# A change to a kernel

A Trainium2 kernel in raw Bass. Each change is traced through the code before it is run; then its result is given, and at the end why.

## The inputs

From the reference program:

~~~python
kernel_name = 'mk_perceiver_d1_seqx_r2_d00bf1'
~~~

The reference program's inputs, by name, type and shape:

~~~text
x: float32 [1, 512, 512]
ctx_1024: float32 [1, 8192, 512]
L0_xattn_Wq: float32 [512, 512]
L0_xattn_bq: float32 [512]
L0_xattn_Wk: float32 [512, 512]
L0_xattn_bk: float32 [512]
L0_xattn_Wv: float32 [512, 512]
L0_xattn_bv: float32 [512]
L0_xattn_Wo: float32 [512, 512]
L0_xattn_bo: float32 [512]
L0_attn_W_Q: float32 [512, 512]
L0_attn_W_K: float32 [512, 512]
L0_attn_W_V: float32 [512, 512]
L0_attn_W_O: float32 [512, 512]
L0_attn_q_ln_w: float32 [32]
L0_attn_q_ln_b: float32 [32]
L0_attn_k_ln_w: float32 [32]
L0_attn_k_ln_b: float32 [32]
L0_attn_sparse_W_V: float32 [16, 32, 128]
L0_attn_sparse_W_O: float32 [16, 128, 32]
L0_ffn_Wg: float32 [512, 8]
L0_ffn_W1: float32 [8, 512, 1024]
L0_ffn_b1: float32 [8, 1024]
L0_ffn_W2: float32 [8, 1024, 512]
L0_ffn_b2: float32 [8, 512]
~~~

## The kernel

This version passes the check below. Parts that the changes do not touch are left out, as marked.

~~~python
from contextlib import ExitStack
import concourse.bass as bass
from concourse import mybir
F32 = mybir.dt.float32
F32R = mybir.dt.float32r
BF16 = mybir.dt.bfloat16
U32 = mybir.dt.uint32
ALU = mybir.AluOpType
ACT = mybir.ActivationFunctionType
AX = mybir.AxisListType
P = 128
D = 512
DC = D // P
N = 512
NT = N // P
M = 8192
CH = 512
NCH = M // CH
KT = CH // P
H = 16
HD = D // H
HG = P // HD
G = H // HG
# ... lines 24 to 27 left out
E = 8
FF = 1024
FC = FF // P
NEG = -3.0e38
STK = 3 * HD
SPILL = 7
AHEAD = 3
XIN = 4
# ... lines 36 to 47 left out
def allocators(nc, stack, tag):
    def sb(name, shape, dt=F32):
        return stack.enter_context(nc.sbuf_tensor(f"{tag}_{name}", shape, dt))
    def pb(name, shape, dt=F32):
        return stack.enter_context(nc.psum_tensor(f"{tag}_{name}", shape, dt))
    def sem(name):
        return stack.enter_context(nc.semaphore(f"{tag}_{name}"))
    return sb, pb, sem
def split_product(pe, out, a, b, last=True, first=True):
# ... lines 57 to 61 left out
        mm = pe.matmul(out, al, bh, start=False, stop=(last and i == n - 1))
# ... lines 63 to 72 left out
def prepare(nc, c):
    c.spent = []
    with ExitStack() as stack:
        sb, pb, _ = allocators(nc, stack, "prep")
        def sem(name):
            c.spent.append(nc.alloc_semaphore(name=f"prep_{name}"))
            return c.spent[-1]
# ... lines 80 to 86 left out
        tp = [pb(f"tp{i}", [P, N]) for i in range(2)]
        qp = [pb(f"qp{i}", [P, N]) for i in range(2)]
        x_in, wq_in, wk_in, wv_in, small_in = (sem(n) for n in ("x_in", "wq_in", "wk_in", "wv_in", "small_in"))
        s_const, s_ident = sem("const"), sem("ident")
        s_stats, s_var, s_std, s_rstd, s_h = sem("stats"), sem("var"), sem("std"), sem("rstd"), sem("h")
        s_tp, s_hT, s_q, s_qT, s_qhi, s_qlo, s_whi, s_wlo = (
            sem(n) for n in ("tp", "hT", "q", "qT", "qhi", "qlo", "whi", "wlo"))
# ... lines 94 to 107 left out
        def _(pool):
            pool.memset(c.ident[:, :], 0.0).then_inc(s_ident, 1)
            pool.wait_ge(s_ident, 1)
            pool.affine_select(out=c.ident[:, :], in_=c.ident[:, :], compare_op=ALU.not_equal, fill=1.0,
                               base=0, pattern=[[-1, P]], channel_multiplier=1).then_inc(s_ident, 1)
# ... lines 113 to 141 left out
        def _(dve):
# ... lines 143 to 145 left out
            dve.tensor_tensor(c.wk_lo[:, :, :], w_raw["wk"][:, :, :], f32(c.wk_hi[:, :, :]), ALU.subtract).then_inc(s_wlo, 1)
            for g in range(G):
# ... lines 148 to 150 left out
                dve.tensor_tensor(c.q_lo[:, g, :], h[:, g, :], f32(c.q_hi[:, g, :]), ALU.subtract).then_inc(s_qlo, 1)
            for g in range(G):
                dve.wait_ge(c.k_hi_done, g + 1)
                dve.scalar_tensor_tensor(out=c.k_lo[:, g, :], in0=c.proj[g % 2][:, :], scalar=c.bk[:, g:g + 1],
                                         in1=f32(c.k_hi[0][:, g, :]), op0=ALU.add, op1=ALU.subtract).then_inc(c.k_lo_done, 1)
        @block.tensor
        def _(pe):
            pe.wait_ge(s_ident, 2)
            pe.wait_ge(s_h, NT)
            for k in range(DC):
# ... lines 161 to 164 left out
                mm.then_inc(s_tp, 1)
# ... lines 166 to 182 left out
def layer_norm(dve, x, h, stats, mv, std, rstd, s_stats, s_var, s_std, s_rstd, s_h):
# ... lines 184 to 189 left out
    dve.tensor_scalar(std[:, :], mv[:, :, 1], EPS, None, ALU.add).then_inc(s_var, 1)
# ... lines 191 to 193 left out
    for t in range(NT):
        dve.tensor_scalar(h[:, t, :], x[:, t, :], mv[:, t, 0:1], rstd[:, t:t + 1],
                          ALU.subtract, ALU.mult).then_inc(s_h, 1)
def project_context(nc, c):
    STEPS = BLOCKS * PER_BLOCK
    AHEAD = 4
# ... lines 200 to 205 left out
    def part_at(i):
        if i + AHEAD < BUSY:
            return i + AHEAD
        later = i + AHEAD - BUSY
        p = BUSY + later // 2
        return p if later % 2 == 0 and p < 2 * (4 * len(ITEMS) - FIRST) else None
    def finished(i):
# ... lines 213 to 219 stand in the diff
        v = sb("v", [P, G, KT, P])
        size = sb("size", [P, ABS, 2 * CH])
        best = sb("best", [P, H * NT, BLOCKS])
        dif = pb("dif", [P, 2 * CH])
        tot = [pb(f"tot{i}", [P, 2 * CH]) for i in range(2)]
        s_out, k_hi_done, k_lo_done = c.s_out, c.k_hi_done, c.k_lo_done
        v_done, s_pair, s_dif, s_size, s_tot, s_max, s_best, s_stack = (
            sem(n) for n in ("v_done", "pair", "dif", "size", "tot", "max", "best", "stack"))
        k_hi_out = [[sem(f"k_hi_out{b}{w}") for w in range(2)] for b in range(2)]
# ... lines 229 to 234 stand in the diff
            return m, r // (2 * NT), r // 2 % NT, r % 2
        @block.sync
        def _(sp):
            def load(i):
                sp.wait_ge(c.s_lo, i - 1)
                sp.dma_start(c.raw[i % 2][:, :, :], c.dram["ctx"][ITEMS[i][1]]).then_inc(c.ctx_in[i % 2], 16)
# ... lines 241 to 269 left out
        def _(pool):
            def pairs(m):
# ... lines 272 to 275 left out
                pool.tensor_tensor(k_sum[m % 2][:, :, :], even, odd, ALU.add).then_inc(s_pair, 1)
                pool.tensor_tensor(k_dif[m % 2][:, :, :], even, odd, ALU.subtract).then_inc(s_pair, 1)
# ... lines 278 to 284 left out
        def _(pe):
# ... lines 286 to 306 left out
            def scores(i, out, keys, done):
                m, g, t, half = place(i)
# ... lines 309 to 334 left out
        def _(act):
            def evacuate(o):
                kind, n = ITEMS[o // 4]
                at, bank = o % 4, proj[o % 2][:, :]
# ... lines 339 to 358 left out
        def _(dve):
# ... lines 360 to 370 left out
            for i in range(STEPS):
                m, g, t, half = place(i)
# ... lines 373 to 384 left out
def stack_copies(engine, stacks, part, place, s_copy):
    for j in range(HG):
# ... lines 387 to 389 left out
        elif engine.engine == mybir.EngineType.Activation:
            engine.activation(dst, src, ACT.Copy).then_inc(s_copy, 1)
        else:
            engine.tensor_copy(dst, src).then_inc(s_copy, 1)
def maximum_rows(nc, block, c, sem, best, shift, shift_hi, rows, s_row):
    s_set, s_turned = sem("set"), sem("turned")
    @block.vector
    def _(dve):
        flat = best[:, :, :].rearrange("p h t -> p (h t)")
        parts = shift[:, MROW:].rearrange("p (i two) -> p i two", two=2)
        dve.memset(shift[:, 0:MROW], 0.0).then_inc(s_set, 1)
        dve.tensor_scalar(shift_hi[:, :], flat, -1.0, None, ALU.mult).then_inc(s_set, 1)
        dve.wait_ge(s_set, 2)
        dve.tensor_copy(parts[:, :, 0], f32(shift_hi[:, :])).then_inc(s_set, 1)
        dve.scalar_tensor_tensor(out=parts[:, :, 1], in0=flat, scalar=-1.0, in1=f32(shift_hi[:, :]),
                                 op0=ALU.mult, op1=ALU.subtract).then_inc(s_set, 1)
# ... lines 406 to 409 left out
    def _(act):
        for h in range(1, H, 2):
            act.wait_ge(s_turned, h + 1)
            act.activation(c.stacks[MROW:MROW + 2, h, :], rows[h % 4][MROW:MROW + 2, :], ACT.Copy).then_inc(s_row[1], 1)
    @block.tensor
    def _(pe):
        pe.wait_ge(s_set, 4)
# ... lines 417 to 423 left out
        for half in range(2):
            pe.wait_ge(s_row[half], H // 2)
def attend_context(nc, c):
    CHUNKS = 3
    BODY = CHUNKS * KT
    TILES = NCH * KT
# ... lines 430 to 437 left out
    with ExitStack() as stack:
        sb, pb, sem = allocators(nc, stack, "att")
# ... lines 440 to 447 left out
        k_in = [sem(f"k_in{b}") for b in range(CHUNKS)]
        v_in = [sem(f"v_in{b}") for b in range(CHUNKS)]
        s_ones, s_sc, s_exp, s_pv, s_add, s_sum, s_whole = (
            sem(n) for n in ("ones", "sc", "exp", "pv", "add", "sum", "whole"))
        s_rs, s_norm, s_out = sem("rs"), sem("norm"), sem("out")
# ... lines 453 to 458 stand in the diff
        @block.gpsimd
        def _(pool):
            for b in range(CHUNKS):
                pool.memset(f32(kst[b][MROW:MROW + 2, :, :]), 1.0).then_inc(s_ones, 1)
        @block.sync
        def _(sp):
            def load(g, i, m):
# ... lines 466 to 469 left out
                for row, part in ((0, 0), (1, 1), (2, 0)):
                    sp.dma_start(f32(kst[b][HD * row:HD * row + HD, :, :]),
                                 c.k_dram[chunk, g, part].rearrange("(j d) k -> d j k", j=HG)).then_inc(k_in[b], 16)
# ... lines 473 to 475 left out
            for g in range(G):
                for m in range(CHUNKS):
                    load(g, 0, m)
                if g == 0:
                    sp.dma_start(c.woT[:, :, :], c.dram["WoT"].rearrange("(k p) o -> p k o", p=P)).then_inc(c.wo_in, 16)
# ... lines 481 to 487 left out
        def _(pe):
            pe.wait_ge(s_ones, CHUNKS)
            def scores(g, i, pair):
# ... lines 491 to 495 left out
                if place >= PAIRS or not isinstance(i, int):
                    pe.wait_ge(s_exp, place + 2 * BODY * i - PAIRS + 1)
# ... lines 498 to 503 left out
            def weighted(g, i, u, first=False):
# ... lines 505 to 507 left out
                pe.wait_ge(s_exp, 2 * (T + BODY * i) + 2)
# ... lines 509 to 520 left out
            def step(g, i, us, before):
                for u in us:
                    for s in range(2):
                        pair = 2 * u + PAIRS + s
                        if not (g == G - 1 and pair >= 2 * TILES):
                            scores(g, i, pair)
                    first = isinstance(i, int) and u == 0
                    if first and g:
                        pe.wait_ge(s_whole, g)
                    weighted(g, i, u, first)
                    if u % UNIT == 1 and (u > 1 or before):
                        if u > 1:
                            if isinstance(i, int) and u < BODY and g:
                                pe.wait_ge(s_rs, g)
                            sums(g, i, u // UNIT - 1)
                        else:
                            sums(*before)
# ... lines 538 to 569 left out
        def _(dve):
            def add(g, i, u):
# ... lines 572 to 608 left out
def add_and_normalise(nc, c, name, srcT, w, w_in, hT, bias=None, h=None):
    with ExitStack() as stack:
        sb, pb, sem = allocators(nc, stack, name)
# ... lines 612 to 617 left out
        tp = pb("tp", [P, DC, N])
        s_mm, s_x, s_stats, s_var, s_std, s_h, s_tp, s_hT = (
            sem(n) for n in ("mm", "x", "stats", "var", "std", "h", "tp", "hT"))
        block = stack.enter_context(nc.Block())
        @block.tensor
        def _(pe):
            pe.wait_ge(w_in, 16)
# ... lines 625 to 635 left out
            mm.then_inc(s_tp, 1)
        @block.vector
        def _(dve):
            for t in range(NT):
                dve.wait_ge(s_mm, t + 1)
                dve.tensor_tensor(c.x[:, t, :], acc[t][:, :], c.x[:, t, :], ALU.add).then_inc(s_x, 1)
                dve.wait_ge(s_x, t + 1)
# ... lines 643 to 646 left out
                dve.tensor_scalar(std[:, t:t + 1], mv[:, t, 1:2], EPS, None, ALU.add).then_inc(s_var, 1)
            for t in range(NT):
# ... lines 649 to 651 left out
                dve.tensor_scalar(h[:, t, :], c.x[:, t, :], mv[:, t, 0:1], rstd[:, t:t + 1],
                                  ALU.subtract, ALU.mult).then_inc(s_h, 1)
            for k in range(DC // 2):
                dve.wait_ge(s_tp, 1)
                dve.tensor_copy(hT[:, k, :], tp[:, k, :]).then_inc(s_h, 1)
            dve.wait_ge(s_h, NT + DC // 2)
        @block.scalar
        def _(act):
# ... lines 660 to 662 left out
            act.wait_ge(s_tp, 1)
            for k in range(DC // 2, DC):
                act.activation(hT[:, k, :], tp[:, k, :], ACT.Copy).then_inc(s_hT, 1)
            act.wait_ge(s_hT, DC // 2)
def load_self_weights(sp, c):
    for w, name, s_in in ((c.swqT, "sWqT", c.sq_in), (c.swkT, "sWkT", c.sk_in),
                          (c.swvT, "sWvT", c.sv_in), (c.swoT, "sWoT", c.so_in)):
        sp.dma_start(w[:, :, :], c.dram[name].rearrange("(k p) o -> p k o", p=P)).then_inc(s_in, 16)
    for j in range(HG):
        sp.dma_start(c.aff[HD * j:HD * j + HD, :], c.dram["affine"]).then_inc(c.aff_in, 16)
def self_projections(nc, c):
    with ExitStack() as stack:
        sb, pb, sem = allocators(nc, stack, "sp")
        total = sb("total", [P, NT * H])
        mean = sb("mean", [P, NT * H])
        spread = sb("spread", [P, NT * H])
        std = sb("std", [P, NT * H])
        rstd = sb("rstd", [P, NT * H])
        cen = sb("cen", [P, NT, D])
        nrm = sb("nrm", [P, NT, D])
        full = sb("full", [P, G, N])
        hi = sb("hi", [P, G, N], F32R)
        lo = sb("lo", [P, G, N], F32R)
        queries = pb("queries", [P, NT, D])
        keys = pb("keys", [P, NT, D])
        turned = queries[:, :, :]
        s_raw, s_cen, s_sq, s_var, s_std, s_nrm, s_tp, s_full, s_hi, s_lo, s_v, s_val, s_ones = (
            sem(n) for n in ("raw", "cen", "sq", "var", "std", "nrm", "tp", "full", "hi", "lo", "v", "val", "ones"))
        s_copy_act, s_copy_dve, s_copy_dma = sem("copy_act"), sem("copy_dve"), sem("copy_dma")
        s_step = sem("step")
        block = stack.enter_context(nc.Block())
        KINDS = ((c.stacks, 1, 2, 0), (c.skst, 2, 1, 2))
        def heads(ap):
            return ap.rearrange("p t (h d) -> p (t h) d", d=HD)
        def wide(ap):
            return ap[:, :].unsqueeze(2).broadcast_to([P, NT * H, HD])
        @block.sync
        def _(sp):
            for n, (stacks, second_hi, _, _) in enumerate(KINDS):
# ... lines 702 to 705 left out
        def _(pe):
# ... lines 707 to 711 left out
            def turn(n):
                pe.wait_ge(s_nrm, n + 1)
                if n:
                    pe.wait_ge(s_full, G)
                for g in range(G):
                    for t in range(NT):
                        mm = pe.transpose(turned[:, g, t * P:(t + 1) * P], nrm[:, t, g * P:(g + 1) * P], c.ident[:, :])
                    mm.then_inc(s_tp, 1)
# ... lines 720 to 735 left out
        def _(dve):
            steps = 0
            def step(instruction):
                nonlocal steps
                steps += 1
                instruction.then_inc(s_step, 1)
                dve.wait_ge(s_step, steps)
            def centre(n, raw):
# ... lines 744 to 748 left out
                dve.tensor_tensor(heads(cen[:, :, :]), heads(raw[:, :, :]), wide(mean), ALU.subtract).then_inc(s_cen, 1)
            def normalise(n):
                dve.wait_ge(s_sq, n + 1)
                step(dve.tensor_reduce(spread[:, :], heads(nrm[:, :, :]), AX.X, ALU.add))
                dve.tensor_scalar(std[:, :], spread[:, :], 1.0 / HD, EPS, ALU.mult, ALU.add).then_inc(s_var, 1)
                dve.wait_ge(s_std, n + 1)
                step(dve.reciprocal(rstd[:, :], std[:, :]))
                dve.tensor_tensor(heads(nrm[:, :, :]), heads(cen[:, :, :]), wide(rstd), ALU.mult).then_inc(s_nrm, 1)
            def split(n):
# ... lines 758 to 761 left out
                for g in range(G):
                    dve.wait_ge(s_full, G * n + g + 1)
                    dve.tensor_copy(hi[:, g, :], full[:, g, :]).then_inc(s_hi, 1)
# ... lines 765 to 776 left out
        def _(act):
# ... lines 778 to 785 left out
            def affine(n):
# ... lines 787 to 789 left out
                for g in range(G):
                    act.wait_ge(s_tp, G * n + g + 1)
                    act.activation(full[:, g, :], turned[:, g, :], ACT.Identity, scale=c.aff[:, col:col + 1],
                                   bias=c.aff[:, col + 1:col + 2]).then_inc(s_full, 1)
# ... lines 794 to 818 left out
def self_attend(nc, c):
    STEPS = HG * NT
    LEAD = STEPS + NT
    with ExitStack() as stack:
        sb, pb, sem = allocators(nc, stack, "sa")
# ... lines 824 to 827 left out
        full = [pb(f"full{i}", [P, N]) for i in range(2)]
# ... lines 829 to 832 left out
        s_full, s_max, s_set, s_hi, s_parts, s_t, s_row, s_sc, s_exp, s_pv, s_rs, s_out = (
            sem(n) for n in ("full", "max", "set", "hi", "parts", "t", "row", "sc", "exp", "pv", "rs", "out"))
        block = stack.enter_context(nc.Block())
        @block.tensor
        def _(pe):
# ... lines 838 to 843 left out
            def turn(h):
# ... lines 845 to 902 left out
        def _(dve):
            parts = shift[:, MROW:].rearrange("p (i two) -> p i two", two=2)
            dve.memset(shift[:, 0:MROW], 0.0).then_inc(s_set, 1)
            def normalise(g):
# ... lines 907 to 911 left out
                dve.tensor_tensor(c.aoT[:, g, :], o[:, :], rs[:, :], ALU.mult).then_inc(s_out, 1)
            for h in range(H):
                for i in range(NT * h, NT * h + NT):
                    dve.wait_ge(s_full, i + 1)
                    dve.tensor_reduce(c.neg[:, h, i % NT:i % NT + 1], full[i % 2][:, :], AX.X, ALU.max).then_inc(s_max, 1)
# ... lines 917 to 919 left out
                dve.tensor_scalar(shift_hi[:, at], best, -1.0, None, ALU.mult).then_inc(s_hi, 1)
                dve.wait_ge(s_hi, h + 1)
                dve.tensor_copy(parts[:, at, 0], f32(shift_hi[:, at])).then_inc(s_parts, 1)
                dve.scalar_tensor_tensor(out=parts[:, at, 1], in0=best, scalar=-1.0, in1=f32(shift_hi[:, at]),
                                         op0=ALU.mult, op1=ALU.subtract).then_inc(s_parts, 1)
# ... lines 925 to 929 left out
def sparse_mix(nc, c):
    with ExitStack() as stack:
        sb, pb, sem = allocators(nc, stack, "mix")
        wv = c.w1[AHEAD - 1][:, 0:H * TOPM // FF, :].rearrange("p k (h m) -> p (k h) m", m=TOPM)
        wo = c.w2[AHEAD - 1][:, 0:HD * TOPM // D, :].rearrange("p k (d m) -> p (k d) m", m=TOPM)
        blank = sb("blank", [P, D])
# ... lines 936 to 945 left out
        yp = [pb(f"yp{g}", [P, N]) for g in range(G)]
        w_in, s_zero, s_vm, s_om, s_bv, s_bo, s_zp, s_z, s_zs, s_y, s_yT = (
            sem(n) for n in ("w_in", "zero", "vm", "om", "bv", "bo", "zp", "z", "zs", "y", "yT"))
        s_top, s_left, s_flat_act, s_flat_dve = sem("top"), sem("left"), sem("flat_act"), sem("flat_dve")
        s_blank, s_wiped = sem("blank"), sem("wiped")
# ... lines 951 to 957 left out
        def _(sp):
            for j in range(HG):
                sp.dma_start(wv[HD * j:HD * j + HD, :, :], c.dram["spVT"]).then_inc(w_in, 16)
            for j in range(2 * HG):
                sp.dma_start(wo[H * j:H * j + H, :, :], c.dram["spOT"]).then_inc(w_in, 16)
            for e in range(AHEAD):
                if e == AHEAD - 1:
                    sp.wait_ge(s_vm, 1)
                    sp.wait_ge(s_om, 1)
                sp.dma_start(c.w1[e][:, :, :], c.dram["W1"][e].rearrange("(k p) f -> p k f", p=P)).then_inc(c.in1[e], 16)
                sp.dma_start(c.w2[e][:, :, :], c.dram["W2"][e].rearrange("(k p) d -> p k d", p=P)).then_inc(c.in2[e], 16)
# ... lines 969 to 975 stand in the diff
            pool.memset(blank[:, :], 0.0).then_inc(s_blank, 1)
            pool.wait_ge(s_om, 2)
            for half in range(2):
                rows = slice(64 * half, 64 * half + 64)
                pool.tensor_copy(bo[rows, :, :], om[rows, :].unsqueeze(1).broadcast_to([64, HG, HD])).then_inc(s_bo, 1)
                pool.wait_ge(s_bo, 3 * half + 1)
                pool.affine_select(out=bo[rows, :, :], in_=bo[rows, :, :], compare_op=ALU.is_ge, fill=0.0, base=0,
                                   pattern=[[-H, HG], [0, HD]], channel_multiplier=1).then_inc(s_bo, 1)
                pool.wait_ge(s_bo, 3 * half + 2)
                pool.affine_select(out=bo[rows, :, :], in_=bo[rows, :, :], compare_op=ALU.is_ge, fill=0.0, base=H - 1,
                                   pattern=[[H, HG], [0, HD]], channel_multiplier=-1).then_inc(s_bo, 1)
            pool.wait_ge(s_bo, 6)
        @block.vector
        def _(dve):
            dve.wait_ge(w_in, 16 * 3 * HG)
            dve.tensor_reduce(vm[:, :], wv[:, :, :], AX.X, ALU.add).then_inc(s_vm, 1)
            dve.tensor_reduce(om[:, :], wo[:, :, :], AX.X, ALU.add).then_inc(s_om, 1)
            dve.wait_ge(s_om, 1)
            dve.tensor_scalar(om[:, :], om[:, :], 1.0 / TOPM, None, ALU.mult).then_inc(s_om, 1)
            dve.wait_ge(s_vm, 1)
            dve.wait_ge(s_zero, 1)
            for j in range(HG):
                rows = slice(HD * j, HD * j + HD)
                dve.tensor_scalar(bv[rows, H * j:H * j + H], vm[rows, :], 1.0 / TOPM, None, ALU.mult).then_inc(s_bv, 1)
# ... lines 1000 to 1018 left out
            for i in range(2):
                dve.wait_ge(s_left, 2 * (KEEP // 8 - 1) + i + 1)
                dve.scalar_tensor_tensor(out=zs[:, i, :], in0=left[:, i, :], scalar=NEG, in1=z[:, i, :],
                                         op0=ALU.is_equal, op1=ALU.mult).then_inc(s_zs, 1)
        @block.tensor
        def _(pe):
# ... lines 1025 to 1032 left out
            for g in range(G):
                pe.wait_ge(s_zs, g // 2 + 1)
                rows = slice(64 * (g % 2), 64 * (g % 2) + 64)
                pe.matmul(yp[g][:, :], bo[rows, :, :].rearrange("p j d -> p (j d)"), zs[rows, g // 2, :],
                          start=True, stop=True).then_inc(s_y, 1)
        @block.scalar
        def _(act):
            for j in range(HG // 2):
                for i in range(HG):
                    dst, src = regroup(j, i)
                    act.activation(dst, src, ACT.Copy).then_inc(s_flat_act, 1)
        @block.scalar
        def _(act):
            for g in range(G):
                act.wait_ge(s_y, g + 1)
                act.activation(c.yT[:, g, :], yp[g][:, :], ACT.Copy).then_inc(s_yT, 1)
            act.wait_ge(s_yT, G)
def route(nc, c):
# ... lines 1051 to 1057 stand in the diff
        every = sb("every", [P, P])
        big = sb("big", [P, NT])
        ex = sb("ex", [P, NT, E])
        su = sb("su", [P, NT])
        ri = sb("ri", [P, NT])
        prob = sb("prob", [P, NT, E])
        top = sb("top", [P, NT, 8])
        idx = sb("idx", [P, NT, 8], U32)
        idf = sb("idf", [P, NT, 8])
        pick = [sb(f"pick{k}", [P, NT, E]) for k in range(2)]
        mask = sb("mask", [P, NT, E])
# ... lines 1069 to 1097 stand in the diff
        def _(pool):
            pool.iota(iota[:, :], pattern=[[1, E]], base=0, channel_multiplier=0,
                      allow_small_or_imprecise_dtypes=True).then_inc(s_set, 1)
# ... lines 1101 to 1116 stand in the diff
            for t in range(NT):
# ... lines 1118 to 1124 stand in the diff
            for t in range(NT):
                for u in range(t):
                    pe.matmul(rank[:, t, :], every[:, :], mask[:, u, :], start=(u == 0), stop=False)
                mm = pe.matmul(rank[:, t, :], earlier[:, :], mask[:, t, :], start=(t == 0), stop=True)
            mm.then_inc(s_rank, 1)
            pe.wait_ge(s_score, 1)
# ... lines 1131 to 1145 stand in the diff
            def step(instruction):
                nonlocal steps
                steps += 1
                instruction.then_inc(s_step, 1)
                dve.wait_ge(s_step, steps)
            def wide(ap, n=E):
                return ap.unsqueeze(2).broadcast_to([P, NT, n])
            def tall(ap):
                return ap.unsqueeze(1).broadcast_to([P, NT, E])
            dve.wait_ge(s_lg, 1)
            step(dve.tensor_reduce(big[:, :], lg[:, :, :], AX.X, ALU.max))
            dve.tensor_tensor(ex[:, :, :], lg[:, :, :], wide(big[:, :]), ALU.subtract).then_inc(s_sub, 1)
            dve.wait_ge(s_exp, 1)
            step(dve.tensor_reduce(su[:, :], ex[:, :, :], AX.X, ALU.add))
            step(dve.reciprocal(ri[:, :], su[:, :]))
            step(dve.tensor_tensor(prob[:, :, :], ex[:, :, :], wide(ri[:, :]), ALU.mult))
            for t in range(NT):
# ... lines 1163 to 1169 stand in the diff
            step(dve.tensor_tensor(two[:, :], top[:, :, 0], top[:, :, 1], ALU.add))
            step(dve.reciprocal(rt[:, :], two[:, :]))
            for k in range(2):
                step(dve.tensor_tensor(c.share[:, k, :], top[:, :, k], rt[:, :], ALU.mult))
            dve.wait_ge(s_mask, 1)
            step(dve.tensor_tensor(mine[:, :, :], prob[:, :, :], mask[:, :, :], ALU.mult))
            dve.tensor_tensor(score[:, :, :], mine[:, :, :], wide(rt[:, :]), ALU.mult).then_inc(s_score, 1)
            dve.wait_ge(s_rank, NT)
# ... lines 1178 to 1182 left out
            for n, by in enumerate((1, 2, 4)):
                dst = upto[n % 2]
                step(dve.tensor_copy(dst[:, 0:by], src[:, 0:by]))
                step(dve.tensor_tensor(dst[:, by:E], src[:, by:E], src[:, 0:E - by], ALU.add))
                src = dst
            step(dve.tensor_tensor(move[:, :], src[:, :], more[0][:, :], ALU.subtract))
            step(dve.tensor_tensor(move[:, :], move[:, :], iota[:, :], ALU.subtract))
            step(dve.tensor_scalar(move[:, :], move[:, :], 128.0, 128.0 * (E - 1), ALU.mult, ALU.add))
            dve.wait_ge(s_rank, NT + 1)
            step(dve.tensor_scalar(late[:, :, :], rank[:, :, :], 128.0, None, ALU.is_ge))
            step(dve.tensor_tensor(late[:, :, :], late[:, :, :], tall(move[:, :]), ALU.mult))
            step(dve.tensor_tensor(place[:, :, :], rank[:, :, :], late[:, :, :], ALU.add))
            step(dve.scalar_tensor_tensor(out=place[:, :, :], in0=tall(iota[:, :]), scalar=128.0, in1=place[:, :, :],
# ... lines 1196 to 1214 stand in the diff
        room = f32(c.stacks[:, :, :])
        xin = [room[:, b, :] for b in range(XIN)]
        gy = room[:, XIN:XIN + 2 * NT, :]
# ... lines 1218 to 1228 stand in the diff
            sem(n) for n in ("tx", "xT", "hp", "hs", "th", "hid", "yp", "y"))
        g_in = [sem(f"g_in{t}") for t in range(NT)]
        s_x, s_done = sem("x"), sem("done")
        block = stack.enter_context(nc.Block())
        @block.sync
        def _(sp):
            def rows(tau):
                if tau >= XIN:
                    sp.wait_ge(s_tx, tau - XIN + 1)
# ... lines 1238 to 1245 stand in the diff
                    b = tau % AHEAD
                    if tau < E:
                        first, second = c.dram["W1"][tau], c.dram["W2"][tau]
                    else:
                        e = sp.value_load(c.owner[0:1, tau - E:tau - E + 1], min_val=0, max_val=E - 1)
                        first = c.dram["W1"][bass.ds(e, 1)].rearrange("one r f -> (one r) f")
                        second = c.dram["W2"][bass.ds(e, 1)].rearrange("one r f -> (one r) f")
                    sp.wait_ge(s_hp, 2 * (tau - AHEAD + 1))
                    sp.dma_start(w1[b][:, :, :], first.rearrange("(k p) f -> p k f", p=P)).then_inc(c.in1[b], 16)
                    if tau >= XIN:
                        rows(tau)
# ... lines 1257 to 1274 stand in the diff
                                            in_offset=bass.IndirectOffsetOnAxis(ap=c.slot[:, NT * k + t:NT * k + t + 1], axis=0)
                                            ).then_inc(g_in[t], 16)
            for t in range(NT):
                pool.wait_ge(g_in[t], 32)
# ... lines 1279 to 1290 stand in the diff
                pe.wait_ge(s_xT, tau + 1)
                for half in range(2):
                    if tau:
                        pe.wait_ge(s_hs, 2 * (tau - 1) + half + 1)
                    for k in range(DC):
                        mm = pe.matmul(hp[half][:, :], xT[tau % 2][:, k, :], w1[b][:, k, 512 * half:512 * half + 512],
                                       start=(k == 0), stop=(k == DC - 1))
                    mm.then_inc(s_hp, 1)
            def turn_hidden(tau):
                for half in range(2):
# ... lines 1301 to 1306 stand in the diff
                    mm.then_inc(s_th, 1)
            def outward(tau):
                b = tau % AHEAD
                pe.wait_ge(c.in2[b], 16 * (tau // AHEAD + 1))
# ... lines 1311 to 1328 stand in the diff
                for half in range(2):
                    act.wait_ge(s_hp, 2 * tau + half + 1)
                    if tau >= 2:
                        act.wait_ge(s_th, 2 * (tau - 2) + half + 1)
                    act.activation(hs[tau % 2][:, 512 * half:512 * half + 512], hp[half][:, :], ACT.Copy).then_inc(s_hs, 1)
                if tau < E:
                    b1 = c.b1[:, :, tau:tau + 1]
                else:
                    e = act.value_load(c.owner[0:1, tau - E:tau - E + 1], min_val=0, max_val=E - 1)
# ... lines 1338 to 1340 left out
                for f in range(FC):
                    half, at = divmod(f, FC // 2)
                    if at == 0:
                        act.wait_ge(s_th, 2 * tau + half + 1)
                    act.activation(hidT[tau % 2][:, f, :], th[half][:, at, :], ACT.Relu, bias=b1[:, f, :]).then_inc(s_hid, 1)
        @block.vector
        def _(dve):
            def take_rows(tau):
                dve.wait_ge(s_tx, tau + 1)
                if tau >= 2:
                    dve.wait_ge(s_hp, 2 * (tau - 1))
                dve.tensor_copy(xT[tau % 2][:, :, :], tx[:, :, :]).then_inc(s_xT, 1)
            def take_out(tau):
# ... lines 1354 to 1374 stand in the diff
    c.k_dram = nc.dram_tensor("keys_scratch", [NCH, G, 2, P, CH], F32).ap()
    c.rows_dram = nc.dram_tensor("rows_scratch", [(E + SPILL) * P, D], F32).ap()
    c.back_dram = nc.dram_tensor("back_scratch", [(E + SPILL) * P, D], F32).ap()
    c.v_dram = nc.dram_tensor("values_scratch", [NCH, G, P, KT, P], F32).ap()
    with ExitStack() as whole:
        sb, pb, sem = allocators(nc, whole, "g")
        c.ident = sb("ident", [P, P])
        c.ones = sb("ones", [P, HD])
        c.one_row = sb("one_row", [1, P])
        c.x = sb("x", [P, NT, D])
# ... lines 1385 to 1389 left out
        with ExitStack() as first:
            sb, pb, sem = allocators(nc, first, "f")
# ... lines 1392 to 1406 left out
        with ExitStack() as own:
            sb, pb, sem = allocators(nc, own, "o")
            c.swoT = sb("swoT", [P, DC, D])
            c.aoT = sb("aoT", [P, G, N])
            c.yT = sb("yT", [P, G, N])
            c.wo_in, c.sq_in, c.sk_in, c.sv_in, c.so_in, c.aff_in = (
                sem(n) for n in ("wo_in", "sq_in", "sk_in", "sv_in", "so_in", "aff_in"))
            with ExitStack() as attention:
                sb, pb, sem = allocators(nc, attention, "a")
# ... lines 1416 to 1424 left out
            with ExitStack() as ffn:
                sb, pb, sem = allocators(nc, ffn, "m")
                c.w1 = [sb(f"w1_{b}", [P, DC, FF]) for b in range(AHEAD)]
                c.w2 = [sb(f"w2_{b}", [P, FC, D]) for b in range(AHEAD)]
                c.in1 = [sem(f"in1_{b}") for b in range(AHEAD)]
                c.in2 = [sem(f"in2_{b}") for b in range(AHEAD)]
                sparse_mix(nc, c)
                c.h = sb("h", [P, NT, D])
                add_and_normalise(nc, c, "so", c.yT, c.swoT, c.so_in, c.hT, h=c.h)
                c.b1 = sb("b1", [P, FC, E])
# ... lines 1435 to 1440 stand in the diff
    import numpy as _np
    import concourse.bacc as _bacc
    from concourse import mybir as _mybir
    from concourse.bass_utils import run_bass_kernel_spmd as _run
    a = {k: _np.asarray(v) for k, v in inputs.items()}
    keep = _np.ascontiguousarray
    column = lambda b: keep(b.reshape(DC, P).T)
    arrays = {
        "x": keep(a["x"][0]),
        "ctx": keep(a["ctx_1024"][0].reshape(NCH, CH, DC, P).transpose(0, 3, 2, 1)),
# ... lines 1451 to 1463 left out
    dram = {n: nc.dram_tensor(f"in_{n}", v.shape, _mybir.dt.from_np(v.dtype), kind="ExternalInput").ap()
            for n, v in arrays.items()}
    dram["out"] = nc.dram_tensor("out_0", (N, D), F32, kind="ExternalOutput").ap()
# ... lines 1467 to 1469 left out
~~~

## The check

Each version is built for the chip and then run in the instruction-level simulator with its race detector on. The run must end, and the outputs must be finite and agree with the reference within bounds. A version can fail by a data race, a semaphore race, a deadlock, NaN or inf, wrong values, a read of memory that it has not written, or a refusal by the build. The simulator fills memory that was never written with NaN and refuses most reads of bytes that still belong to an earlier tile. The race detector takes semaphore waits and drains, with what follows from them, as order. Queue order serves between TensorE's matmuls and transposes, except in the row-tile case below; on another engine it does not order a compute instruction's write after an earlier compute instruction's read, whatever the distance. It also counts as data races, when nothing orders them, two engines on one PSUM bank and 32-partition quadrant, reads included; two matmuls from different row tiles of one tiling mode into one bank and quadrant; and two Pool instructions in which different Q7 cores both read or both write the same 16 partitions, the cores being counted from each operand's start partition. A wait on an engine's compute instruction covers its earlier compute instructions. Most reads of SBUF or PSUM bytes last written under another tensor's name are refused, padding included.

## Change 1, to the kernel above

~~~diff
--- before.py
+++ after.py
@@ -213,7 +213,11 @@
         parts = range(AHEAD) if i == 0 else [part_at(i - 1)]
         return [FIRST + p // 2 for p in parts if p is not None and p % 2]
     with ExitStack() as stack:
-        sb, pb, sem = allocators(nc, stack, "ctx")
+        sb, pb, _ = allocators(nc, stack, "ctx")
+        used = []
+        def sem(name):
+            used.append(nc.alloc_semaphore(name=f"ctx_{name}"))
+            return used[-1]
         hi, lo, k_hi, k_lo, proj = c.hi, c.lo, c.k_hi, c.k_lo, c.proj
         k_sum = [sb(f"k_sum{b}", [P, G, CH], F32R) for b in range(2)]
         k_dif = [sb(f"k_dif{b}", [P, G, CH], F32R) for b in range(2)]
@@ -229,6 +233,7 @@
         k_lo_out = [sem(f"k_lo_out{w}") for w in range(2)]
         v_out = [sem(f"v_out{w}") for w in range(2)]
         nc.clear_and_free_semaphores(c.spent)
+        c.spent = used
         block = stack.enter_context(nc.Block())
         def place(i):
             m, r = divmod(i, PER_BLOCK)
@@ -453,6 +458,7 @@
         s_row = [sem(f"row{half}") for half in range(2)]
         shift = sb("shift", [P, MROW + 2 * H * NT])
         shift_hi = sb("shift_hi", [P, H * NT], F32R)
+        nc.clear_and_free_semaphores(c.spent)
         block = stack.enter_context(nc.Block())
         rows = [sc[i // 2][:, i % 2 * N:i % 2 * N + N] for i in range(4)]
         maximum_rows(nc, block, c, sem, c.neg, shift, shift_hi, rows, s_row)
@@ -969,7 +975,9 @@
             sp.wait_ge(s_blank, 1)
             sp.dma_start(c.rows_dram.rearrange("(n p) d -> p n d", p=P),
                          blank[:, :].unsqueeze(1).broadcast_to([P, E + SPILL, D])).then_inc(s_wiped, 16)
-            sp.wait_ge(s_wiped, 16)
+            sp.dma_start(c.back_dram[(E + SPILL - 2) * P:, :].rearrange("(n p) d -> p n d", p=P),
+                         blank[:, :].unsqueeze(1).broadcast_to([P, 2, D])).then_inc(s_wiped, 16)
+            sp.wait_ge(s_wiped, 32)
         @block.gpsimd
         def _(pool):
             pool.memset(bv[:, :], 0.0).then_inc(s_zero, 1)
@@ -1051,7 +1059,6 @@
     with ExitStack() as stack:
         sb, pb, sem = allocators(nc, stack, "rt")
         wg = sb("wg", [P, DC, E])
-        b2 = sb("b2", [E, D])
         iota = sb("iota", [P, E])
         turn = sb("turn", [P, SPILL])
         earlier = sb("earlier", [P, P])
@@ -1069,29 +1076,26 @@
         score = sb("score", [P, NT, E])
         two = sb("two", [P, NT])
         rt = sb("rt", [P, NT])
-        scT = sb("scT", [E, N])
         more = [sb(f"more{k}", [P, E]) for k in range(3)]
         upto = [sb(f"upto{k}", [P, E]) for k in range(2)]
         move = sb("move", [P, E])
         late = sb("late", [P, NT, E])
         place = sb("place", [P, NT, E])
         mine = sb("mine", [P, NT, E])
-        slot = sb("slot", [P, 2, NT])
         passed = sb("passed", [P, SPILL, E])
         owner = sb("owner", [P, SPILL])
         lg = pb("lg", [P, NT, E])
         rank = pb("rank", [P, NT, E])
         count = pb("count", [P, E])
         tp = pb("tp", [P, N])
-        ac = [pb(f"ac{t}", [P, D]) for t in range(NT)]
-        w_in, s_lg, s_step, s_exp, s_set, s_mask, s_rank, s_score, s_tp, s_scT, s_ac = (
-            sem(n) for n in ("w_in", "lg", "step", "exp", "set", "mask", "rank", "score", "tp", "scT", "ac"))
-        s_sub, s_slot, s_owner, s_spread = sem("sub"), sem("slot"), sem("owner"), sem("spread")
+        w_in, s_lg, s_step, s_exp, s_set, s_mask, s_rank, s_score, s_tp, s_scT = (
+            sem(n) for n in ("w_in", "lg", "step", "exp", "set", "mask", "rank", "score", "tp", "scT"))
+        s_sub, s_slot, s_owner = sem("sub"), sem("slot"), sem("owner")
         block = stack.enter_context(nc.Block())
         @block.sync
         def _(sp):
             sp.dma_start(wg[:, :, :], c.dram["Wg"].rearrange("(k p) e -> p k e", p=P)).then_inc(w_in, 16)
-            sp.dma_start(b2[:, :], c.dram["b2"]).then_inc(w_in, 16)
+            sp.dma_start(c.b2[:, :], c.dram["b2"]).then_inc(w_in, 16)
             sp.dma_start(c.b1[:, :, :], c.dram["b1"]).then_inc(w_in, 16)
             sp.wait_ge(w_in, 48)
         @block.gpsimd
@@ -1101,16 +1105,17 @@
             pool.iota(turn[:, :], pattern=[[1, SPILL]], base=0, channel_multiplier=0,
                       allow_small_or_imprecise_dtypes=True).then_inc(s_set, 1)
             pool.memset(every[:, :], 1.0).then_inc(s_set, 1)
-            pool.wait_ge(s_set, 3)
+            pool.iota(c.number[:, :], pattern=[[1, P]], base=0, channel_multiplier=0,
+                      allow_small_or_imprecise_dtypes=True).then_inc(s_set, 1)
+            pool.wait_ge(s_set, 4)
             pool.affine_select(out=earlier[:, :], in_=every[:, :], compare_op=ALU.is_gt, fill=0.0,
                                base=0, pattern=[[1, P]], channel_multiplier=-1).then_inc(s_set, 1)
-            pool.wait_ge(s_set, 4)
+            pool.wait_ge(s_set, 5)
             for k in range(2):
                 pool.wait_ge(s_slot, k + 1)
                 for t in range(NT):
                     pool.indirect_dma_start(out=c.rows_dram, out_offset=bass.IndirectOffsetOnAxis(ap=c.slot[:, NT * k + t:NT * k + t + 1], axis=0),
-                                            in_=c.h[:, t, :], in_offset=None).then_inc(s_spread, 16)
-            pool.wait_ge(s_spread, 16 * 2 * NT)
+                                            in_=c.h[:, t, :], in_offset=None).then_inc(c.s_spread, 16)
         @block.tensor
         def _(pe):
             pe.wait_ge(w_in, 48)
@@ -1118,7 +1123,7 @@
                 for k in range(DC):
                     mm = pe.matmul(lg[:, t, :], c.hT[:, k, t * P:(t + 1) * P], wg[:, k, :], start=(k == 0), stop=(k == DC - 1))
             mm.then_inc(s_lg, 1)
-            pe.wait_ge(s_set, 4)
+            pe.wait_ge(s_set, 5)
             pe.wait_ge(s_mask, 1)
             for t in range(NT):
                 pe.matmul(count[:, :], every[:, :], mask[:, t, :], start=(t == 0), stop=(t == NT - 1)).then_inc(s_rank, 1)
@@ -1131,15 +1136,13 @@
             for t in range(NT):
                 mm = pe.transpose(tp[0:E, t * P:(t + 1) * P], score[:, t, :], c.ident[:, :])
             mm.then_inc(s_tp, 1)
-            pe.wait_ge(s_scT, 1)
-            for t in range(NT):
-                pe.matmul(ac[t][:, :], scT[:, t * P:(t + 1) * P], b2[:, :], start=True, stop=True).then_inc(s_ac, 1)
         @block.scalar
         def _(act):
             act.wait_ge(s_sub, 1)
             act.activation(ex[:, :, :], ex[:, :, :], ACT.Exp).then_inc(s_exp, 1)
             act.wait_ge(s_tp, 1)
-            act.activation(scT[:, :], tp[0:E, :], ACT.Copy).then_inc(s_scT, 1)
+            act.activation(c.scT[:, :], tp[0:E, :], ACT.Copy).then_inc(s_scT, 1)
+            act.wait_ge(s_scT, 1)
         @block.vector
         def _(dve):
             steps = 0
@@ -1163,7 +1166,7 @@
                 step(dve.max(out=top[:, t, :], in_=prob[:, t, :]))
                 step(dve.max_index(out=idx[:, t, :], in_max=top[:, t, :], in_values=prob[:, t, :]))
             step(dve.tensor_copy(idf[:, :, :], idx[:, :, :]))
-            dve.wait_ge(s_set, 4)
+            dve.wait_ge(s_set, 5)
             for k in range(2):
                 step(dve.tensor_tensor(pick[k][:, :, :], tall(iota[:, :]), wide(idf[:, :, k]), ALU.is_equal))
             dve.tensor_tensor(mask[:, :, :], pick[0][:, :, :], pick[1][:, :, :], ALU.add).then_inc(s_mask, 1)
@@ -1196,19 +1199,17 @@
                                           op0=ALU.mult, op1=ALU.add))
             for k in range(2):
                 step(dve.tensor_tensor(mine[:, :, :], pick[k][:, :, :], place[:, :, :], ALU.mult))
-                step(dve.tensor_reduce(slot[:, k, :], mine[:, :, :], AX.X, ALU.add))
-                dve.tensor_copy(c.slot[:, NT * k:NT * k + NT], slot[:, k, :]).then_inc(s_slot, 1)
+                step(dve.tensor_reduce(c.where[:, k, :], mine[:, :, :], AX.X, ALU.add))
+                dve.tensor_copy(c.slot[:, NT * k:NT * k + NT], c.where[:, k, :]).then_inc(s_slot, 1)
             step(dve.tensor_tensor(passed[:, :, :], turn[:, :].unsqueeze(2).broadcast_to([P, SPILL, E]),
                                    src[:, :].unsqueeze(1).broadcast_to([P, SPILL, E]), ALU.is_ge))
             step(dve.tensor_reduce(owner[:, :], passed[:, :, :], AX.X, ALU.add))
             dve.tensor_scalar(c.owner[:, :], owner[:, :], E - 1.0, None, ALU.min).then_inc(s_owner, 1)
-            for t in range(NT):
-                dve.wait_ge(s_ac, t + 1)
-                step(dve.tensor_tensor(c.x[:, t, :], ac[t][:, :], c.x[:, t, :], ALU.add))
             dve.wait_ge(s_owner, 1)
             dve.wait_ge(s_slot, 2)
 def experts(nc, c):
     TILES = E + SPILL
+    KEPT = TILES - 2
     with ExitStack() as stack:
         sb, pb, sem = allocators(nc, stack, "ex")
         w1, w2 = c.w1, c.w2
@@ -1218,11 +1219,20 @@
         xT = [sb(f"xT{b}", [P, DC, P]) for b in range(2)]
         hs = [sb(f"hs{b}", [P, FF]) for b in range(2)]
         hidT = [sb(f"hidT{b}", [P, FC, P]) for b in range(2)]
-        ysb = [sb(f"ysb{b}", [P, D]) for b in range(2)]
+        ysb = [c.yT[:, 2 + b, :] for b in range(2)]
         hp = [pb(f"hp{i}", [P, 512]) for i in range(2)]
         yp = [pb(f"yp{i}", [P, D]) for i in range(2)]
         tx = pb("tx", [P, DC, P])
         th = [pb(f"th{i}", [P, FC // 2, P]) for i in range(2)]
+        spare = pb("spare", [P, D])
+        off = sb("off", [P, 2, NT])
+        own, *part = [c.aoT[:, n, :].rearrange("p (t q) -> p t q", q=P) for n in range(3)]
+        back = [c.yT[:, n, :].rearrange("p (t q) -> p t q", q=P) for n in range(2)]
+        bias = [bank.rearrange("p f q -> p (f q)") if n >= 2 else bank
+                for n, bank in enumerate((yp[0][:, :], yp[1][:, :], th[0][:, :, :], th[1][:, :, :]))]
+        last = [hp[0][:, :], hp[1][:, :], tx[:, :, :].rearrange("p k q -> p (k q)"), spare[:, :]]
+        s_own, s_bias, s_plus, s_step, s_part, s_turn, s_back, s_last, s_full = (
+            sem(n) for n in ("own", "bias", "plus", "step", "part", "turn", "back", "last", "full"))
         x_in = [sem(f"x_in{b}") for b in range(XIN)]
         y_out = [sem(f"y_out{b}") for b in range(2)]
         s_tx, s_xT, s_hp, s_hs, s_th, s_hid, s_yp, s_y = (
@@ -1238,8 +1248,9 @@
                 sp.dma_start(xin[tau % XIN], c.rows_dram[tau * P:tau * P + P, :]).then_inc(x_in[tau % XIN], 16)
             def store(tau):
                 sp.wait_ge(s_y, tau + 1)
-                sp.dma_start(c.back_dram[tau * P:tau * P + P, :], ysb[tau % 2][:, :]).then_inc(y_out[tau % 2], 16)
-            for tau in range(XIN):
+                sp.dma_start(c.back_dram[tau * P:tau * P + P, :], ysb[tau % 2]).then_inc(y_out[tau % 2], 16)
+            sp.wait_ge(c.s_spread, 16 * 2 * NT)
+            for tau in range(1, XIN):
                 rows(tau)
             for tau in range(AHEAD, TILES + 1):
                 if tau < TILES:
@@ -1257,18 +1268,16 @@
                     sp.wait_ge(s_yp, tau - AHEAD + 1)
                     sp.dma_start(w2[b][:, :, :], second.rearrange("(k p) d -> p k d", p=P)).then_inc(c.in2[b], 16)
                     store(tau - AHEAD)
-            for tau in range(TILES - AHEAD, TILES):
+            for tau in range(TILES - AHEAD, KEPT):
                 store(tau)
-            for b in range(2):
-                sp.wait_ge(y_out[b], 16 * ((TILES + 1 - b) // 2))
-            for t in range(NT):
-                sp.wait_ge(s_x, 2 * t + 2)
+            for t in range(NT):
+                sp.wait_ge(s_full, t + 1)
                 sp.dma_start(c.dram["out"][t * P:t * P + P, :], c.x[:, t, :]).then_inc(s_done, 16)
             sp.wait_ge(s_done, 16 * NT)
         @block.gpsimd
         def _(pool):
             for b in range(2):
-                pool.wait_ge(y_out[b], 16 * ((TILES + 1 - b) // 2))
+                pool.wait_ge(y_out[b], 16 * ((KEPT + 1 - b) // 2))
             for t in range(NT):
                 for k in range(2):
                     pool.indirect_dma_start(out=gy[:, 2 * t + k, :], out_offset=None, in_=c.back_dram,
@@ -1279,12 +1288,40 @@
         @block.tensor
         def _(pe):
             def turn_rows(tau):
-                pe.wait_ge(x_in[tau % XIN], 16 * (tau // XIN + 1))
+                pe.wait_ge(x_in[tau % XIN], 16 * ((tau - 1) // XIN + 1) if tau % XIN else 16 * (tau // XIN))
                 if tau:
                     pe.wait_ge(s_xT, tau)
                 for k in range(DC):
                     mm = pe.transpose(tx[:, k, :], xin[tau % XIN][:, k * P:(k + 1) * P], c.ident[:, :])
                 mm.then_inc(s_tx, 1)
+            def own_rows():
+                pe.wait_ge(s_own, 2 * NT)
+                for k in range(DC):
+                    for t in range(NT):
+                        mm = pe.matmul(tx[:, k, :], c.h[:, t, k * P:(k + 1) * P], own[:, t, :],
+                                       start=(t == 0), stop=(t == NT - 1))
+                mm.then_inc(s_tx, 1)
+                for t in range(NT):
+                    pe.matmul(bias[t], c.scT[:, t * P:(t + 1) * P], c.b2[:, :], start=True, stop=True).then_inc(s_bias, 1)
+            def turn_shares(n):
+                pe.wait_ge(s_part, n + 1)
+                pe.wait_ge(s_back, n)
+                if n == 0:
+                    pe.wait_ge(s_xT, TILES)
+                for t in range(NT):
+                    mm = pe.transpose(tx[:, t, :], part[n][:, t, :], c.ident[:, :])
+                mm.then_inc(s_turn, 1)
+            def join(n):
+                tau = KEPT + n
+                pe.wait_ge(s_y, tau + 1)
+                pe.wait_ge(s_back, 2)
+                if n == 0:
+                    pe.wait_ge(s_hs, 2 * TILES)
+                for t in range(NT):
+                    mm = pe.matmul(last[t], back[n][:, t, :], ysb[tau % 2], start=(n == 0), stop=(n == 1),
+                                   skip_group_check=True)
+                    if n == 1:
+                        mm.then_inc(s_last, 1)
             def hidden(tau):
                 b = tau % AHEAD
                 pe.wait_ge(c.in1[b], 16 * (tau // AHEAD + 1))
@@ -1301,6 +1338,8 @@
                     pe.wait_ge(s_hs, 2 * tau + half + 1)
                     if tau:
                         pe.wait_ge(s_hid, FC * (tau - 1) + FC // 2 * (half + 1))
+                    else:
+                        pe.wait_ge(s_plus, 3 + half)
                     for f in range(FC // 2):
                         at = (FC // 2 * half + f) * P
                         mm = pe.transpose(th[half][:, f, :], hs[tau % 2][:, at:at + P], c.ident[:, :])
@@ -1311,18 +1350,26 @@
                 pe.wait_ge(s_hid, FC * (tau + 1))
                 if tau >= 2:
                     pe.wait_ge(s_y, tau - 1)
+                else:
+                    pe.wait_ge(s_plus, tau + 1)
                 for f in range(FC):
                     mm = pe.matmul(yp[tau % 2][:, :], hidT[tau % 2][:, f, :], w2[b][:, f, :], start=(f == 0), stop=(f == FC - 1))
                 mm.then_inc(s_yp, 1)
-            turn_rows(0)
+            own_rows()
             for tau in range(TILES):
                 hidden(tau)
                 if tau + 1 < TILES:
                     turn_rows(tau + 1)
+                else:
+                    turn_shares(0)
                 if tau:
                     outward(tau - 1)
+                if tau + 1 == TILES:
+                    turn_shares(1)
                 turn_hidden(tau)
+            join(0)
             outward(TILES - 1)
+            join(1)
         @block.scalar
         def _(act):
             for tau in range(TILES):
@@ -1354,21 +1401,60 @@
                 dve.wait_ge(s_yp, tau + 1)
                 if tau >= 2:
                     dve.wait_ge(y_out[tau % 2], 16 * (tau // 2))
-                dve.tensor_copy(ysb[tau % 2][:, :], yp[tau % 2][:, :]).then_inc(s_y, 1)
+                dve.tensor_copy(ysb[tau % 2], yp[tau % 2][:, :]).then_inc(s_y, 1)
+            steps = 0
+            def step(instruction):
+                nonlocal steps
+                steps += 1
+                instruction.then_inc(s_step, 1)
+                dve.wait_ge(s_step, steps)
+            def shares(n):
+                step(dve.tensor_scalar(off[:, :, :], c.where[:, :, :], float(P * (KEPT + n)), None, ALU.subtract))
+                for t in range(NT):
+                    step(dve.tensor_scalar(part[n][:, t, :], c.number[:, :], off[:, 0, t:t + 1], c.share[:, 0, t:t + 1],
+                                           ALU.is_equal, ALU.mult))
+                    step(dve.tensor_scalar(own[:, t, :], c.number[:, :], off[:, 1, t:t + 1], c.share[:, 1, t:t + 1],
+                                           ALU.is_equal, ALU.mult))
+                    step(dve.tensor_tensor(part[n][:, t, :], part[n][:, t, :], own[:, t, :], ALU.add))
+                dve.sem_inc(s_part, 1)
+            def take_shares(n):
+                dve.wait_ge(s_turn, n + 1)
+                dve.tensor_copy(back[n][:, :, :], tx[:, :, :]).then_inc(s_back, 1)
+            for t in range(NT):
+                dve.tensor_scalar(own[:, t, :], c.number[:, :], c.where[:, 0, t:t + 1], None, ALU.is_equal).then_inc(s_own, 1)
+            for t in range(NT):
+                dve.wait_ge(s_own, t + 1)
+                dve.scalar_tensor_tensor(out=own[:, t, :], in0=c.number[:, :], scalar=c.where[:, 1, t:t + 1],
+                                         in1=own[:, t, :], op0=ALU.is_equal, op1=ALU.add).then_inc(s_own, 1)
             take_rows(0)
+            for t in range(NT):
+                dve.wait_ge(s_bias, t + 1)
+                dve.tensor_tensor(c.x[:, t, :], bias[t], c.x[:, t, :], ALU.add).then_inc(s_plus, 1)
             for tau in range(TILES):
                 if tau + 1 < TILES:
                     take_rows(tau + 1)
+                else:
+                    take_shares(0)
                 if tau:
                     take_out(tau - 1)
-            take_out(TILES - 1)
+                if tau + 1 == TILES:
+                    take_shares(1)
+                if tau in (2, 3):
+                    shares(tau - 2)
             for t in range(NT):
                 dve.wait_ge(g_in[t], 32)
                 for k in range(2):
                     if k:
                         dve.wait_ge(s_x, 2 * t + 1)
+                    else:
+                        dve.wait_ge(s_plus, t + 1)
                     dve.scalar_tensor_tensor(out=c.x[:, t, :], in0=gy[:, 2 * t + k, :], scalar=c.share[:, k, t:t + 1],
                                              in1=c.x[:, t, :], op0=ALU.mult, op1=ALU.add).then_inc(s_x, 1)
+            take_out(TILES - 1)
+            for t in range(NT):
+                dve.wait_ge(s_last, t + 1)
+                dve.wait_ge(s_x, 2 * t + 2)
+                dve.tensor_tensor(c.x[:, t, :], last[t], c.x[:, t, :], ALU.add).then_inc(s_full, 1)
 def perceiver_layer(nc, dram):
     c = Ctx()
     c.dram = dram
@@ -1435,6 +1521,10 @@
                 c.slot = sb("slot", [P, 2 * NT], U32)
                 c.owner = sb("owner", [P, SPILL], U32)
                 c.share = sb("share", [P, 2, NT])
+                c.where = sb("where", [P, 2, NT])
+                c.number = sb("number", [P, P])
+                c.scT, c.b2 = sb("scT", [E, N]), sb("b2", [E, D])
+                c.s_spread = sem("spread")
                 route(nc, c)
                 experts(nc, c)
 def kernel(**inputs):
~~~

### Trace

**Step 1. The diff in order.**
- `project_context`: `sem` now uses `nc.alloc_semaphore`; after the `prep` clear, `c.spent = used`.
- `attend_context`: clears and frees those semaphores before its block.
- `sparse_mix`: zeroes the last two tiles of `back_dram`; `s_wiped` goes to 32.
- `route`: `b2`, `scT`, `slot` become `c.b2`, `c.scT`, `c.where`; adds `c.number`; `s_set` ends at 5; banks `ac` go; the spread wait goes and `c.s_spread` outlives the block; the bias add into `c.x` goes.
- `experts`: `KEPT = 13`; bank `spare`; `own`, `part` in `c.aoT`; `back`, `ysb` in `c.yT`; tile 0 by matmul; tiles 13 and 14 joined by matmul; new semaphores own, bias, plus, step, part, turn, back, last, full.
- `perceiver_layer`: allocates the shared tensors and `c.s_spread`.

**Step 2. Semaphore recycling.** Could the clear meet a late increment? It follows the context block, whose last waits are left out. The same idiom clears `c.spent` from `prepare`. After the new clear, `maximum_rows` calls `sem("set")` and `sem("turned")`, and DVE increments `s_set` at once. If the allocator handed back a just-cleared number and nothing ordered the clear before DVE, that would be a semaphore race. The printed `prep` list alone has 5+2+5+8 = 20 semaphores, freed earlier; printed `att` names take 3+3+7+3+2 = 18, so older free numbers may remain. Which number is given, and what order the clear carries, is builder behaviour that is not printed. This stays a residual risk and is not a finding.

**Step 3. Blank DMAs.** Both read `blank` after `s_blank`; `sp.wait_ge(s_wiped, 32)` is the full sum of both. `(E + SPILL - 2) * P` is row 1664, so rows 1664 to 1919 become zero. Tiles 0 to 12 are stored in `experts`.

**Step 4. `s_set`.** Pool: two iotas, memset and iota give 4; `affine_select` gives 5. Pool waits 4 before reading `every`; PE and DVE wait 5. The old 3/4 pair has moved by one everywhere shown.

**Step 5. Removed spread wait.** Eight indirect DMAs give 128. They read `c.h` and `c.slot`, which no printed line rewrites afterwards. The reader of `rows_dram` is SP, behind `sp.wait_ge(c.s_spread, 16 * 2 * NT)`. All eight must land to meet it, so a shared semaphore does no harm.

**Step 6. Removed `ac` block.** `s_scT` has a replacement: ACT waits 1 before leaving. `c.b2` is covered by `w_in` 48. `c.where` is written through `step`, hence complete before `c.slot` copies it.

**Step 7. Banks and space in `experts`.** `hp` 2, `yp` 2, `tx` 1, `th` 2, `spare` 1: eight banks, exactly full. SBUF loses 4096 bytes of `ysb` and gains about 4700 (`scT` 2048, `b2` 2048, `number` 512, three small ones). The growth is about 0.6 KiB; the full total cannot be formed. `aoT` and `yT` keep their own names, so no bytes change owner there, and their earlier users sit in finished blocks.

**Step 8. Tile 0.** DVE issues four compares, `s_own` 1 to 4, then four accumulating ones, each after `s_own >= t + 1`, reaching 8. PE waits `2 * NT` = 8. The product of `c.h[:, t, k*P..]` transposed with `own[:, t, :]` is [feature, slot], which is the layout the transposes gave. For each `k` the group finishes before the next start clears the bank's bits. Slots without a token give 0. `own` is rewritten in `shares(0)` only after `take_rows(0)` waited `s_tx` 1, which covers the matmuls.

**Step 9. `x_in` counts.** SP loads 1, 2, 3, then 4 to 14. Tile 1: 16*(0+1) = 16. Tile 4: 16*(4//4) = 16, the first load of slot 0. Tile 8: 32. Tile 13: 16*(12//4+1) = 64, the fourth load of slot 1 (1, 5, 9, 13). All match.

**Step 10. Bias banks.** They are `yp0`, `yp1`, `th0`, `th1`. DVE reads each after `s_bias >= t + 1`. Is PE's next write held? `outward(0)` waits `s_plus` 1, `outward(1)` waits 2, and `turn_hidden(0)` waits 3 and 4. DVE issues all four adds after `take_rows(0)`, before any wait on later PE work, so there is no cycle. K is 8 rows at partition 0, one row tile.

**Step 11. `shares`.** At tau 2 and 3 every DVE instruction goes through `step`, so `off`, `part` and `own` are ordered, and `sem_inc(s_part)` follows a completed wait. The value is share times (slot − 1664 − 128n equals q), for both picks. Two fp32 pointer scalars share a dtype.

**Step 12. Last trip, tau 14.** PE: `hidden`, `turn_shares(0)`, `outward(13)`, `turn_shares(1)`, `turn_hidden(14)`, `join(0)`, `outward(14)`, `join(1)`. DVE: `take_shares(0)`, `take_out(13)`, `take_shares(1)`, gather sums, `take_out(14)`, final adds. `turn_shares(0)` waits `s_xT` 15, after the last `tx` read; `turn_shares(1)` waits `s_back` 1. `join(0)` needs `s_y` 14 from `take_out(13)`, `s_back` 2, and `s_hs` 30, so ACT has left `hp0` and `hp1`. `outward(14)` needs `s_y` 13. `join(1)` needs `s_y` 15; DVE meanwhile waits on gathers that need only stores up to tile 12, then `s_yp` 15. No cycle appears.

**Step 13. Stores and `ysb`.** The loop stores 0 to 11, and `range(12, 13)` stores 12. `y_out[0]` totals 7*16 (0, 2, ..., 12) and `y_out[1]` totals 6*16. Pool waits 16*(14//2) = 112 and 16*(13//2) = 96. `take_out(14)` waits 112, `take_out(13)` waits 96; both are reachable. `join(0)` reads `ysb[1]`, `join(1)` reads `ysb[0]`, and nothing overwrites them.

**Step 14. Accumulation over two joins.** `join(0)` starts in four banks, and `join(1)` adds with `start=False`. Between them only `yp[0]` is written, so the bits stay set as the Trainium skill's "PSUM — Partial Sum Buffer" describes. `back[n][:, t, :]` transposed times `ysb` gives [token, D]. Gathered rows in tiles 13 and 14 are zero, so each share counts once.

**Step 15. `c.x`.** The order is `s_plus` t+1, then `s_x` 2t+1, 2t+2, then `s_last` t+1 with `s_x` 2t+2, then `s_full`. SP writes out after `s_full`. PE has finished bank `last[t]` when DVE reads it, and its later writes go to other banks.

**Step 16. Weighing.** No printed line gives a certain fault. The riskiest new access is `join` into the `hp` and `tx` banks, closed by `pe.wait_ge(s_hs, 2 * TILES)` and `pe.wait_ge(s_back, 2)`. What remains open is the recycled semaphore for `s_set` in step 2, then a small space growth. The forecast is a pass.

Verdict before the run: it passes the check (chance of passing: 77 in 100).

### Result

The version failed with a semaphore race.

~~~text
SemaphoreRace: PE (I-6382) waits for semaphore $127 att_set >= 4 but is not ordered after Pool (I-6336) (cleared it to 0), which can make it false again: on hardware the wait may pass before that, after it, or never.
~~~

## Trying a fix

Step 2 describes this fault, though only as a risk: `$127 att_set` was recycled, Pool's I-6336 is the new clear, and PE's I-6382 is `pe.wait_ge(s_set, 4)`. Both `maximum_rows` semaphores need allocation before the clear frees numbers, as `project_context` already does; that keeps the clear.

~~~diff
--- before.py
+++ after.py
@@ -397,6 +397,5 @@
         else:
             engine.tensor_copy(dst, src).then_inc(s_copy, 1)
-def maximum_rows(nc, block, c, sem, best, shift, shift_hi, rows, s_row):
-    s_set, s_turned = sem("set"), sem("turned")
+def maximum_rows(nc, block, c, s_set, s_turned, best, shift, shift_hi, rows, s_row):
     @block.vector
     def _(dve):
@@ -456,4 +455,5 @@
             sem(n) for n in ("ones", "sc", "exp", "pv", "add", "sum", "whole"))
         s_rs, s_norm, s_out = sem("rs"), sem("norm"), sem("out")
+        s_set, s_turned = sem("set"), sem("turned")
         s_row = [sem(f"row{half}") for half in range(2)]
         shift = sb("shift", [P, MROW + 2 * H * NT])
@@ -462,5 +462,5 @@
         block = stack.enter_context(nc.Block())
         rows = [sc[i // 2][:, i % 2 * N:i % 2 * N + N] for i in range(4)]
-        maximum_rows(nc, block, c, sem, c.neg, shift, shift_hi, rows, s_row)
+        maximum_rows(nc, block, c, s_set, s_turned, c.neg, shift, shift_hi, rows, s_row)
         @block.gpsimd
         def _(pool):
~~~

Every printed `att` semaphore now gets its number while the `ctx` numbers are still held, so the clear touches none of them. The peak within `attend_context` rises by two semaphores, likely within the 256 on the core, of which some are reserved. A left-out use of `sem` inside `maximum_rows` would break the build, which is unlikely. The larger risk is a second fault in the long `experts` change that this race hid, though steps 8 to 15 found its counts and orders consistent. Chance of passing: 83 in 100.

The patched version passed the check.

The pass confirms that allocating `set` and `turned` before the clear removes the race. It leaves the order of the clear untested for an allocation made between the clear and its block, and the patched version was not run on a chip. The patch cures the fault and keeps the whole change; it gives up only two numbers, held beside the `ctx` ones. That nothing left out of `maximum_rows` uses `sem` was a guess, and the build bore it out.

## Why change 1 failed

The deciding rule is the message's: a wait that comes after a clear in the program must be ordered after it, where that clear can make the wait false again. Before the change `attend_context` had no such clear between its allocations and its block.

A chip would be harmed: the Trainium skill's "Trainium Architecture — The Big Picture" says engines run in parallel and synchronize only through semaphores, and the message names the hardware outcomes.

The trace in hindsight. Step 2 went wrong. It named this semaphore and a race with the clear, though against DVE's increments where the message names PE's wait, then closed with "This stays a residual risk and is not a finding", assuming that "older free numbers may remain" and that the clear might carry an order.

Its counts, 20 printed `prep` names and 18 printed `att` names, are right but leave out the six of `c.wo_in, c.sq_in, c.sk_in, c.sv_in, c.so_in, c.aff_in`, taken in between. That makes 24 against 20. The sum cannot settle which number is handed out, since other scopes also release semaphores, but it gave no support for safety.

The printed code showed a sharper sign. `project_context` clears after its printed allocations, while the new clear in `attend_context` precedes a call that allocates two more. "The same idiom clears `c.spent` from `prepare`" missed that difference, and the patched version passed once it was removed. Step 16 then ranked `join` as the riskiest access and this only as open.

Step 7 has a slip without effect: it lists "three small ones" where the diff adds two small tensors, `off` and `where`, and its total of about 4700 bytes still holds. The counts rechecked in steps 8, 9, 12 and 13 hold.

To carry over. When a change clears and frees semaphores just before a block, check that every semaphore used in that block, including those allocated inside called helpers, is allocated before the clear, or that its uses are ordered after the clear; otherwise a freed number can return while its clear is still unordered with the new waits.
